# A change to a kernel

A Trainium2 kernel in raw Bass. Each change is traced through the code before it is run; then its result is given, and at the end why.

## The inputs

The reference program's inputs, by name, type and shape:

~~~text
x: float32 [6250, 64]
src: int32 [206250]
dst: int32 [206250]
edge_type_8: int32 [206250]
edge_weight: float32 [206250]
L0_gnn_conv_W: float32 [4, 64, 64]
L0_gnn_conv_b: float32 [4, 64]
L0_gnn_att_W: float32 [4, 1, 128]
L0_gnn_conv_nw: float32 [4, 64]
L0_gnn_conv_nb: float32 [4, 64]
L0_gnn_hid_W: float32 [4, 64, 64]
L0_gnn_hid_b: float32 [4, 64]
L0_gnn_hid_nw: float32 [4, 64]
L0_gnn_hid_nb: float32 [4, 64]
L1_gnn_head_w: float32 [64]
L1_gnn_head_b: float32 [1]
L1_gnn_tail_w: float32 [64]
L1_gnn_tail_b: float32 [1]
L1_gnn_rel_w: float32 [8]
L2_gnn_W1_root: float32 [64, 64]
L2_gnn_W1_rel: float32 [64, 64]
L2_gnn_b1: float32 [64]
L2_gnn_W2_root: float32 [64, 64]
L2_gnn_W2_rel: float32 [64, 64]
L2_gnn_b2: float32 [64]
~~~

## The kernel

This version passes the check below. Parts that the changes do not touch are left out, as marked.

~~~python
from contextlib import ExitStack
import concourse.bass as bass
from concourse import mybir
F32 = mybir.dt.float32
BF16 = mybir.dt.bfloat16
U8 = mybir.dt.uint8
FP8 = mybir.dt.float8e4
I32 = mybir.dt.int32
U16 = mybir.dt.uint16
ALU = mybir.AluOpType
ACT = mybir.ActivationFunctionType
AX = mybir.AxisListType.X
P = 128
N = 6250
# ... lines 15 to 20 left out
TF = 1620
EP = P * TF
LAYERS = 4
NTYPES = 8
CH = 27
NCH = TF // CH
OR = 4
PB = 9
NBK = CH // PB
TC = 108
LO = 112
H1 = 7
# ... lines 33 to 38 stand in the diff
NREC = EP // KC
KCOL = -(-NREC // P)
NRB = 74
NDB = NRB // 2
UC = 8
GU = KC // UC
HC = 2 * UC
HS = P // HC
PART = 4
EVERY = PART // 4
# ... lines 49 to 51 left out
PHASES = [(1, 5), (5, 10), (10, NCH // OR)]
# ... lines 53 to 68 left out
assert NRB * P == E // KC + N and NDB % 2 == 1 and TF % CH == 0 and TF % TC == 0 and NCH % OR == 0
def gnn(nc, x_in, src, dst, etype, eweight, conv_W, conv_b, att_W, conv_nw, conv_nb, hid_W, hid_b, hid_nw, hid_nb,
        head_w, head_b, tail_w, tail_b, rel_w, W1_root, W1_rel, b1, W2_root, W2_rel, b2, out):
    with ExitStack() as ctx:
        def sb(name, shape, dt=F32):
            return ctx.enter_context(nc.sbuf_tensor(name, shape, dt))
        def sem(name):
            return ctx.enter_context(nc.semaphore(name))
# ... lines 77 to 82 left out
        digit_rows = dram("digit_rows", (3, TF, P), U8)
        onehots = dram("onehots", (NCH, P, CH * P), U8)
# ... lines 85 to 88 left out
        rel_d = dram("rel_d", (P, TF))
# ... lines 90 to 101 left out
        cont = space[:, 22600:24220]
# ... lines 103 to 122 left out
        lastc = sb("lastc", [P, 1])
        row_a = sb("row_a", [1, P])
        row_b = sb("row_b", [1, P + 1])
        rowc = sb("rowc", [1, 4, P])
        nextc = sb("nextc", [P, 1])
        carry = sb("carry", [P, 1])
# ... lines 129 to 154 left out
        VF = V[:, :, :].rearrange("p j f -> p (j f)")
        SQ = flats[:, :, :].rearrange("p a t -> p (a t)")[:, 0:NB * F].rearrange("p (j f) -> p j f", f=F)
        peF, zF = flats[:, 0, :], flats[:, 1, :]
        junk = VF[:, 1400:1400 + TF]
# ... lines 159 to 163 left out
        srcFi = view(0, TF, I32)
        dstFi = view(TF, TF, I32)
        srcF = view(2 * TF, TF)
        at = 4 * TF
# ... lines 168 to 170 left out
        digits8 = view(at, 3 * (TF // TC) * P // 4, U8).rearrange("p (k x) -> p k x", k=3); at += 3 * (TF // TC) * P // 4
        assert at <= 19360
        srcR = VF[0:TC, 0:(TF // TC) * P]
        dig = [arena[0:TC, at + i * (TF // TC) * P:at + (i + 1) * (TF // TC) * P] for i in range(3)]
        bcast = view(at + TT, OR * CH * P // 4, U8).rearrange("p (h e) -> p h e", h=OR)
        dstrows = view(0, NB * P, I32)
        assert at + TT + OR * CH * P // 4 <= 19360 and at + 3 * (TF // TC) * P <= 19360
# ... lines 178 to 209 left out
        etyI = view(3456, TF, I32)
        rel_of = view(3456 + TF, TF)
        rel_sum = view(3456 + 2 * TF, TF)
# ... lines 213 to 215 left out
        ohb = share(0, OR * CH * P // 4, U8).rearrange("p (h e) -> p h e", h=OR)
        ohr = view(0, OR * CH * P // 4, U8).rearrange("p (h e) -> p h e", h=OR)
        rowbox = share(3840, 3 * P).rearrange("p (h e) -> p h e", h=3)
        lo8 = share(6780, TF // 4, U8)
        padi = share(8400, P, I32)[0:16, :]
        signs = share(4224, TT)
        hi8 = share(6780 + TF // 4, TF // 4, U8)
        d16 = share(6780 + TF // 2, TF // 2, U16)
# ... lines 224 to 239 left out
        pb = [psum[:, i, :] for i in range(8)]
        tb = [pb[6], pb[7]]
        thirds = [psum[:, i, 0:3 * F].rearrange("p (k f) -> p f k", k=3) for i in range(2)]
        memz = sem("memz"); padz = sem("padz"); padded = sem("padded"); loaded = sem("loaded")
        consts = sem("consts"); identz = sem("identz")
        low_ready = sem("low_ready"); low_psum = sem("low_psum"); low_copied = sem("low_copied")
        low_stored = sem("low_stored")
        rows_ready = sem("rows_ready")
        w_psum = sem("w_psum")
# ... lines 249 to 255 stand in the diff
        xt_init = sem("xt_init"); heads_found = sem("heads_found"); ety_loaded = sem("ety_loaded")
        x_ready = sem("x_ready"); xt_psum = sem("xt_psum"); xt_copied = sem("xt_copied")
# ... lines 258 to 264 stand in the diff
        scan_ready = sem("scan_ready"); scan_stored = sem("scan_stored"); ends_gathered = [sem(f"ends_gathered{g}") for g in range(len(PARTS))]
# ... lines 266 to 279 stand in the diff
        w_kept = sem("w_kept"); codes_stored = sem("codes_stored"); w_stored = sem("w_stored"); w_split = sem("w_split"); w_first = sem("w_first"); w_rest = sem("w_rest"); cw_loaded = [sem("cw_loaded0"), sem("cw_loaded1")]
        hi_made = sem("hi_made"); codes_ready = sem("codes_ready"); hot_ready = sem("hot_ready")
        adj_psum = sem("adj_psum"); adj_made = sem("adj_made"); wgt_psum = sem("wgt_psum"); wgt_made = sem("wgt_made")
        mixed = sem("mixed"); rowt_ready = sem("rowt_ready"); slot_rows = sem("slot_rows"); slots_copied = sem("slots_copied")
        spot_ready = sem("spot_ready"); spotted = sem("spotted"); summed = sem("summed"); half_summed = sem("half_summed")
        adj_stored = [sem("adj_stored0"), sem("adj_stored1")]
        ones_back = sem("ones_back"); split_ready = sem("split_ready"); adj_loaded = [sem("adj_loaded0"), sem("adj_loaded1")]
        cast_act = sem("cast_act"); cast_dve = sem("cast_dve"); applied = sem("applied"); row_ready = sem("row_ready")
        place_ready = sem("place_ready"); placed = sem("placed"); merged = sem("merged")
# ... lines 289 to 297 left out
        def _(sp):
# ... lines 299 to 317 left out
            with nc.allow_non_contiguous_dma(reason="columns of a few words"):
# ... lines 319 to 332 left out
                for tile, pad in ((srcFi, src_pad), (dstFi, dst_pad)):
                    sp.dma_start(tile, pad.rearrange("(p t) -> p t", t=TF)).then_inc(loaded, 16)
                sp.dma_start(prevc[1:P, :], dst_pad.rearrange("(p t) -> p t", t=TF)[0:P - 1, TF - 1:TF]).then_inc(loaded, 16)
            with nc.allow_non_contiguous_dma(reason="the first edge of every tile"):
                sp.dma_start(base_i, dst_pad[0:TT * P].rearrange("(t e) -> t e", e=P)[:, 0:1].rearrange("t a -> a t")).then_inc(tile_row, 16)
            sp.wait_ge(keyz, 1)
            with nc.allow_non_contiguous_dma(reason="the first edge of every chunk"):
# ... lines 340 to 348 left out
            rows_of = [digit_rows[k].rearrange("(c t) e -> c (t e)", t=CH) for k in range(3)]
# ... lines 350 to 353 left out
            for h in range(OR):
                digits_in(h, slice(h, h + 1))
            sp.wait_ge(enc_ready, 3)
            for tile, full in ((lo8, lo_d), (hi8, hi_d), (d16, d16_d)):
                sp.dma_start(full.rearrange("(p t) -> p t", t=TF), tile).then_inc(enc_stored, 16)
            sp.wait_ge(next_ready, 1)
            sp.dma_start(nextc[0:P - 1, :], cont[1:P, 0:1]).then_inc(next_loaded, 16)
            sp.wait_ge(heads_zero, 1)
            sp.dma_start(heads_d.rearrange("(p t) a -> p (t a)", t=TF), zF).then_inc(heads_loaded, 16)
            with sp.Fori(1, NCH // OR) as i:
                for h in range(OR):
                    sp.wait_ge(oh_made, i * OR + (h + 1 - OR))
                    sp.sem_inc(sp_ok, 1)
                    sp.dma_start(onehots[bass.ds(i * OR + (h - OR), 1)].rearrange("a p e -> (a p) e"), ohb[:, h, :]).then_inc(oh_saved[h], 16)
                    digits_in(h, bass.ds(i * OR + h, 1))
            for h in range(OR):
                sp.wait_ge(oh_made, NCH - OR + 1 + h)
                sp.dma_start(onehots[NCH - OR + h], ohb[:, h, :]).then_inc(oh_saved[h], 16)
            sp.wait_ge(enc_stored, 48)
            sp.dma_start(rec_d[:, 0:KC], lo_d.rearrange("(c e) -> c e", e=KC)).then_inc(rec_stored, 16)
            sp.dma_start(rec_d[:, KC:2 * KC], hi_d.rearrange("(c e) -> c e", e=KC)).then_inc(rec_stored, 16)
            sp.dma_start(rec_d[:, 2 * KC:4 * KC].bitcast(U16), d16_d.rearrange("(c e) -> c e", e=KC)).then_inc(rec_stored, 16)
            def pick_loads(k):
                for h in range(OR):
                    if k == 1:
# ... lines 379 to 389 stand in the diff
            def scan_out(n, tile):
                sp.wait_ge(scan_ready, n + 1)
                sp.dma_start(scans_d.rearrange("(p t) a -> p (t a)", t=TF), tile).then_inc(scan_stored, 16)
# ... lines 393 to 399 stand in the diff
                    with nc.allow_non_contiguous_dma(reason="columns of halves of blocks"):
                        for table, halves in ((slot_rec, half_rec), (slot_dst, half_dst)):
                            for b in range(2):
                                for w in range(2):
                                    sp.dma_start(halves[KC * b:KC * b + KC, w:NRB:2], table[KC * w:KC * w + KC, b:NRB:2]).then_inc(half_moved, 16)
                if k == 1:
                    sp.wait_ge(code_read, CODES)
                    for n in range(2):
                        for which, tile in ((0, loT), (1, hiT)):
                            sp.dma_start(cw_d[n, :, :, which * P:(which + 1) * P].rearrange("d p x -> p d x"),
                                         tile.rearrange("p (d x) -> p d x", x=P)).then_inc(codes_stored, 16)
                if k == 2:
# ... lines 412 to 415 left out
                    sp.dma_start(etyI, ety_pad.rearrange("(p t) -> p t", t=TF)).then_inc(ety_loaded, 16)
                if k == 3:
                    sp.wait_ge(rel_w_ready, 1)
                    sp.dma_start(rel_d, rel_sum).then_inc(tile_saved, 16)
            whole, tail = node_dram(x_in)
            sp.wait_ge(x_ready, 2 * LAYERS + 1)
            sp.dma_start(V[:, 0:NB - 1, :], whole).then_inc(x_back, 16)
            sp.dma_start(V[0:LAST, NB - 1, :], tail).then_inc(x_back, 16)
            sp.wait_ge(x_ready, 2 * LAYERS + 2)
# ... lines 425 to 431 stand in the diff
                for b in range(2):
                    for w in range(2):
                        sp.dma_start(denom[KC * w:KC * w + KC, b:NRB:2], denom_half[KC * b:KC * b + KC, w:NRB:2]).then_inc(denom_moved, 16)
            for q in range(NWT):
                sp.wait_ge(w_split, q + 1)
                lo, hi = 4 * q, min(4 * q + 4, NDB)
                sp.dma_start(cw_d[0, lo:hi, :, 2 * P:5 * P].rearrange("d p x -> p d x"),
                             w_cols[:, lo * HS:hi * HS, :, :].rearrange("p (d t) k c -> p d (t k c)", t=HS)).then_inc(w_rest if q else w_first, 16)
            def codes_in(n):
# ... lines 441 to 447 left out
            def pair(n, i, h, more=True):
                if n == 0:
                    for b in range(2):
                        sp.wait_ge(adj_made, i * (4 * GU) + (2 * h + b + 1) * GU)
                        sp.sem_inc(sp_ok, 1)
                        at = slice(4 * i + 2 * h + b, 4 * i + 2 * h + b + 1) if isinstance(i, int) else bass.ds(i * 4 + (2 * h + b), 1)
                        sp.dma_start(adj_d[at].rearrange("b p x -> (b p) x"), adj[:, b, :, :].rearrange("p a s -> p (a s)")).then_inc(adj_stored[b], 16)
                if more:
                    sp.wait_ge(hot_ready, i * (2 * HS) + (n * NDB * HS + (h + 1) * HS))
                    sp.sem_inc(sp_ok, 1)
                    at = slice(2 * i + h + 2, 2 * i + h + 3) if isinstance(i, int) else bass.ds(i * 2 + (h + 2), 1)
                    sp.dma_start(cw[:, h, :], cw_d[n, at].rearrange("d p x -> (d p) x")).then_inc(cw_loaded[h], 16)
            def pairs(n):
                with sp.Fori(0, NDB // 2 - 1) as i:
# ... lines 462 to 469 left out
            def apply_loads(n):
# ... lines 471 to 478 left out
                with sp.Fori(1, NRB // 2) as i:
                    for h in range(2):
                        sp.wait_ge(cast_act, i * 2 + (n * NRB - 1 + h))
                        sp.wait_ge(cast_dve, i * 2 + (n * NRB - 1 + h))
                        sp.sem_inc(sp_ok, 1)
                        sp.dma_start(adj8[:, h, :], adj_d[bass.ds(i * 2 + h, 1)].rearrange("b p x -> (b p) x")).then_inc(adj_loaded[h], 16)
# ... lines 485 to 490 left out
            sp.dma_start(V[:, :, :], x_d.rearrange("(j p) f -> p j f", p=P)).then_inc(x_back, 16)
# ... lines 492 to 499 left out
        def _(pool):
# ... lines 501 to 516 left out
            for j in range(NB):
                nc.gpsimd.indirect_dma_start(out=dstrows[:, j * P:(j + 1) * P], out_offset=None,
                                             in_=dst_pad.rearrange("(t e) -> t e", e=P),
                                             in_offset=bass.IndirectOffsetOnAxis(ap=starts[:, j:j + 1], axis=0)).then_inc(drows, 16)
            def scatter_heads(n):
                pool.wait_ge(spread_ready, n + 1)
                pool.wait_ge(heads_found, 1)
                pool.wait_ge(heads_loaded, 16 * (n + 1))
                for j in range(HI):
                    nc.gpsimd.indirect_dma_start(out=heads_d, out_offset=bass.IndirectOffsetOnAxis(ap=heads_at[0:LO, j:j + 1], axis=0),
                                                 in_=spread[0:LO, j:j + 1], in_offset=None).then_inc(heads_done, 16)
            def gather_ends(n, stored):
                pool.wait_ge(scan_stored, 16 * stored)
                for g, (lo, hi) in enumerate(PARTS):
                    for j in range(lo, hi):
                        nc.gpsimd.indirect_dma_start(out=gath[:, j:j + 1], out_offset=None, in_=scans_d,
                                                     in_offset=bass.IndirectOffsetOnAxis(ap=ends[:, j:j + 1], axis=0)).then_inc(ends_gathered[g], 16)
            def gather_chunks(out, table, each):
                for b in range(NRB):
                    nc.gpsimd.indirect_dma_start(out=out[:, b * each:(b + 1) * each], out_offset=None, in_=table,
                                                 in_offset=bass.IndirectOffsetOnAxis(ap=half_rec[:, b:b + 1], axis=0)).then_inc(
                                                     rec_rows if table is rec_d else weight_rows[b // 8], 16)
# ... lines 539 to 556 left out
        def _(act):
            act.wait_ge(memz, 3)
            for c in range(TF // TC):
                act.wait_ge(low_psum, c + 1)
                nc.scalar.copy(srcR[:, c * P:(c + 1) * P], tb[c % 2][0:TC, 0:P]).then_inc(low_copied, 1)
# ... lines 562 to 564 left out
            def copy_xt(e):
                for g in range(NXG):
                    n = min(4, NB - 4 * g) * P
                    act.wait_ge(xt_psum, e * NXG + g + 1)
                    nc.scalar.copy(xT[0:F, g * 512:g * 512 + n], tb[g % 2][0:F, 0:n]).then_inc(xt_copied, 1)
# ... lines 570 to 592 left out
            for k in range(LAYERS):
# ... lines 594 to 597 left out
                if k == 1:
                    act.wait_ge(rec_rows, 16 * NRB)
                    nc.scalar.copy(lo_row.rearrange("p (b e) -> p b e", e=KC), rec_lo).then_inc(lo_rows, 1)
# ... lines 601 to 612 left out
            def pair(n, i, h, unit=True, mix=True, put=True):
                D = i * 2 + (n * NDB + h)
                fixed = isinstance(i, int)
                for k in range(2 * GU):
# ... lines 617 to 630 left out
                    if put and k == 0:
                        act.wait_ge(slot_rows, D - 1)
                        if n == 0:
                            two = slice(4 * i + 2 * h - 4, 4 * i + 2 * h - 2) if fixed else bass.ds(i * 4 + (2 * h - 4), 2)
# ... lines 635 to 641 left out
            def weighted_sum(n):
                pair(n, 0, 0, mix=False, put=False)
                pair(n, 0, 1, put=False)
                with act.Fori(1, NDB // 2) as i:
# ... lines 646 to 661 left out
            for n in range(2):
# ... lines 663 to 668 left out
                with act.Fori(1, NRB // 4) as q:
# ... lines 670 to 678 left out
        def _(pe):
# ... lines 680 to 691 left out
            for c in range(TF // TC):
                if c >= 2:
                    pe.wait_ge(low_copied, c - 1)
                nc.tensor.transpose(tb[c % 2][0:TC, 0:P], srcF[:, c * TC:(c + 1) * TC], ident[:, :]).then_inc(low_psum, 1)
            pe.wait_ge(low_copied, TF // TC)
# ... lines 697 to 700 left out
            def transpose_x(e):
                pe.wait_ge(x_ready, e + 1 if e < 2 * LAYERS else e + 2)
                for g in range(NXG):
                    if e or g >= 2:
                        pe.wait_ge(xt_copied, e * NXG + g - 1)
                    for j in range(4 * g, min(4 * g + 4, NB)):
                        mm = nc.tensor.transpose(tb[g % 2][0:F, (j - 4 * g) * P:(j - 4 * g + 1) * P], X[:, j, :], ident[:, :])
# ... lines 708 to 714 left out
            def chunk_from(rows, h):
                for b in range(NBK):
                    for t in range(PB):
                        c = (b * PB + t) * P
                        for r in range(3):
                            mm = nc.tensor.matmul(pb[(h % 2) * NBK + b][:, t * HI:(t + 1) * HI], rows[:, h, c:c + P].bitcast(FP8),
                                                  table[:, r, :], start=(r == 0), stop=(r == 2))
                mm.then_inc(pick_psum, 1)
            def first_pick():
                pe.wait_ge(table_ready, 1)
                for h in range(OR):
                    pe.wait_ge(oh_made, h + 1)
                    if h >= 2:
                        pe.wait_ge(pick_read, h - 1)
                    chunk_from(ohb, h)
                for phase, (lo, hi) in enumerate(PHASES):
                    with pe.Fori(lo, hi) as i:
                        for h in range(OR):
                            pe.wait_ge(oh_made, i * OR + (h + 1))
                            pe.wait_ge(pick_read, i * OR + (h - 1))
                            pe.sem_inc(pe_ok, 1)
                            chunk_from(ohb, h)
                    if phase == 1:
                        pe.wait_ge(rp_ready, 2)
                        nc.tensor.transpose(tb[0][0:NB, 0:P], small[:, 2, :], ident[:, :]).then_inc(rp_psum, 1)
                        pe.wait_ge(rp_loaded, 32)
                        nc.tensor.transpose(tb[1][:, 0:NB], rowbox[0:NB, 1, :],
                                            ident[0:NB, 0:NB]).then_inc(en_psum, 1)
                        nc.tensor.transpose(tb[1][0:LO, P:P + HI], rowbox[0:HI, 2, 0:LO], ident[0:HI, 0:HI]).then_inc(en_psum, 1)
                        pe.wait_ge(last_ready, 1)
                        nc.tensor.transpose(tb[0][0:1, 0:P], lastc[:, :], ident[:, :]).then_inc(row_psum, 1)
                        pe.wait_ge(last_ready, 2)
                        nc.tensor.transpose(tb[0][0:1, 0:P], lastc[:, :], ident[:, :]).then_inc(row_psum, 1)
            def pick(k):
                pe.wait_ge(table_ready, k + 1)
                for h in range(OR):
# ... lines 751 to 767 stand in the diff
                        pe.wait_ge(mm_read, n * NMG + g - 5)
                    for j in range(8 * g, min(8 * g + 8, NB)):
                        o = pb[g % 6][:, (j - 8 * g) * F:(j - 8 * g + 1) * F]
                        mm = nc.tensor.matmul(o, xT[0:F + 1, j * P:(j + 1) * P], weights, start=True, stop=more is None)
                        if more is not None:
                            mm = nc.tensor.matmul(o, acc[0:F, j * P:(j + 1) * P], more, start=False, stop=True)
                    mm.then_inc(mm_psum, 1)
            def slots():
                pe.wait_ge(key_onehot, 1)
# ... lines 777 to 784 left out
            def codes():
                pe.wait_ge(lo_rows, 1)
                pe.wait_ge(hi_rows, 1)
                for g in range(CODES):
                    if g >= 4:
                        pe.wait_ge(code_read, g - 3)
                    row = lo_row if g % 2 == 0 else hi_row
                    for q in range(8 * (g // 2), min(8 * (g // 2) + 8, NDB)):
                        mm = nc.tensor.transpose(pb[g % 4].bitcast(BF16)[:, (q % 8) * P:(q % 8 + 1) * P], row[:, q * P:(q + 1) * P], ident_bf[:, :])
# ... lines 794 to 806 left out
                pe.wait_ge(wt_split, (n + 1) * NWT)
            for k in range(LAYERS):
                if k == 0:
                    pe.wait_ge(bb_copied, 4)
                transpose_x(2 * k)
                if k == 0:
                    pe.wait_ge(xt_init, 2)
                scalars(k)
                if k == 0:
# ... lines 816 to 822 stand in the diff
                if k == 1:
                    codes()
                if k == 2:
                    weights(0)
                transpose_x(2 * k + 1)
                products(k, hidT[:, k, :])
# ... lines 829 to 835 stand in the diff
                u = i * (4 * GU) + (n * NDB * 2 * GU + h * 2 * GU + k + 1)
                hot = i * (2 * HS) + (n * NDB * HS + h * HS + k // 2 + 1)
                early = k if isinstance(i, int) and n + i + h == 0 else 2
                ring = (k // 2) % 2
                if n == 0:
                    if k % 2 == 0:
                        pe.wait_ge(codes_ready, hot)
                    if early >= 1:
                        pe.wait_ge(adj_made, u - 1)
# ... lines 845 to 863 left out
            def pair(n, i, h, unit=True, mix=True, put=True):
                D = i * 2 + (n * NDB + h)
                M = F + 1 if n == 0 else F
                for k in range(2 * GU):
# ... lines 868 to 878 left out
                    if mix and k < MIXED:
                        if k == 0:
                            pe.wait_ge(wgt_made, i * (4 * GU) + (n * NDB * 2 * GU + h * 2 * GU))
                            if n or not isinstance(i, int) or 2 * i + h > 1:
# ... lines 883 to 922 left out
            def blocks(n):
# ... lines 924 to 926 left out
                with pe.Fori(1, NRB // 4) as q:
# ... lines 928 to 954 left out
        def _(dve):
            count = [0]
            def link(ins):
                count[0] += 1
                ins.then_inc(link_done, 1)
                dve.wait_ge(link_done, count[0])
# ... lines 961 to 974 left out
            link(nc.vector.tensor_copy(zF, dstFi))
            link(nc.vector.tensor_copy(prevf[:, :], prevc[:, :]))
            link(nc.vector.tensor_tensor(cont[:, 1:TF], zF[:, 1:TF], zF[:, 0:TF - 1], ALU.is_equal))
            link(nc.vector.tensor_tensor(cont[:, 0:1], zF[:, 0:1], prevf[:, :], ALU.is_equal))
# ... lines 979 to 981 left out
            nc.vector.memset(row_a[:, :], 0.0).then_inc(x_ready, 1)
            dve.wait_ge(low_copied, TF // TC)
            whole, tmp, tmq = dig
            link(nc.vector.tensor_scalar(whole, srcR, 0.25, 1.0 / LO, ALU.add, ALU.mult))
            link(nc.vector.tensor_copy(tmp.bitcast(I32), whole))
            link(nc.vector.tensor_copy(whole, tmp.bitcast(I32)))
            link(nc.vector.scalar_tensor_tensor(tmp, whole, -float(LO), srcR, ALU.mult, ALU.add))
            link(nc.vector.tensor_scalar(tmq, tmp, 0.0, None, ALU.is_lt))
            link(nc.vector.scalar_tensor_tensor(tmp, tmq, float(LO), tmp, ALU.mult, ALU.add))
# ... lines 991 to 997 left out
            nc.vector.tensor_copy(d16, zF).then_inc(enc_ready, 1)
# ... lines 999 to 1002 left out
            nc.vector.memset(zF, 0.0).then_inc(heads_zero, 1)
# ... lines 1004 to 1007 left out
            link(nc.vector.tensor_scalar(reset[:, :], cont[:, :], CAP, None, ALU.mult))
# ... lines 1009 to 1016 left out
            link(nc.vector.scalar_tensor_tensor(digit[:, :], edge_of[:, 0:1], -float(LO), iota_col[:, :], ALU.mult, ALU.add))
            link(nc.vector.scalar_tensor_tensor(digit[:, :], edge_of[:, 1:2], -float(LO + H2), digit[:, :], ALU.mult, ALU.add))
            link(nc.vector.tensor_scalar(edge_of[:, :], edge_of[:, :], BELOW, None, ALU.mult))
            for r in range(2):
                link(nc.vector.tensor_scalar(other[:, r, :], other[:, r, :], 0.0, edge_of[:, r:r + 1], ALU.not_equal, ALU.mult))
            link(nc.vector.tensor_tensor(other[:, 2, :], other[:, 0, :], other[:, 1, :], ALU.add))
            def table_of(k):
# ... lines 1024 to 1026 left out
                link(nc.vector.scalar_tensor_tensor(rest[:, 2, :], pqs[:, :, 0], is_lo[:, 0:1], other[:, 2, :], ALU.mult, ALU.add))
# ... lines 1028 to 1032 left out
            def pick_of(at, h):
                banks = psum[:, h * NBK:(h + 1) * NBK, 0:PB * HI].rearrange("p b (t a) -> p b t a", a=HI)
                nc.vector.tensor_reduce(peF[:, at].rearrange("p (b t) -> p b t", t=PB), banks, AX, ALU.max).then_inc(pick_read, 1)
            def columns(h):
                nc.vector.tensor_scalar(ohb[:, h, :], bcast[:, h, :], digit[:, 0:1], ONE_FP8, ALU.is_equal,
                                        ALU.mult).then_inc(oh_made, 1)
            def first_rows():
                dve.wait_ge(counted, NB)
                link(nc.vector.tensor_scalar(small[:, 1, :], small[:, 0, :], 0.5, TT / 2.0 - 1.0, ALU.mult, ALU.add))
# ... lines 1042 to 1044 left out
            def row_bounds():
                dve.wait_ge(drows, 16 * NB)
                for j in range(NB):
                    link(nc.vector.tensor_scalar(junk[:, 0:P], dstrows[:, j * P:(j + 1) * P], node_id[:, j:j + 1], None, ALU.is_lt,
                                                 ALU.add, accum_out=small[:, 0, j:j + 1]))
                link(nc.vector.scalar_tensor_tensor(small[:, 2, :], small[:, 1, :], float(P), small[:, 0, :], ALU.mult, ALU.add))
                link(nc.vector.tensor_scalar(small[:, 3, :], node_id[:, :], float(-N), 0.0, ALU.add, ALU.max))
                link(nc.vector.tensor_tensor(small[:, 2, :], small[:, 2, :], small[:, 3, :], ALU.add))
                nc.vector.memset(row_b[:, 0:1], 0.0).then_inc(rp_ready, 1)
                link(nc.vector.tensor_reduce(lastc[:, :], cont[:, :], AX, ALU.min))
                dve.wait_ge(rp_psum, 1)
                nc.vector.tensor_copy(rowbox[0:NB, 0, :], tb[0][0:NB, 0:P]).then_inc(rp_copied, 1)
                dve.wait_ge(en_psum, 2)
                nc.vector.tensor_copy(heads_at[0:LO, :], tb[1][0:LO, P:P + HI]).then_inc(heads_found, 1)
                link(nc.vector.tensor_scalar(small[:, 4, :], tb[1][:, 0:NB], -1.0, None, ALU.add))
                link(nc.vector.tensor_copy(ends[:, :], small[:, 4, :]))
                nc.vector.memset(row_b[:, :], 0.0).then_inc(last_ready, 1)
                dve.wait_ge(row_psum, 1)
                link(nc.vector.tensor_copy(rowc[:, 0, :], tb[0][0:1, 0:P]))
                link(nc.vector.tensor_scalar(rowc[:, 1, :], rowc[:, 0, :], CAP, None, ALU.mult))
                link(nc.vector.tensor_scalar(rowc[:, 2, :], rowc[:, 0, :], 1.0, CAP, ALU.subtract, ALU.mult))
                dve.wait_ge(next_loaded, 16)
                link(nc.vector.tensor_reduce(lastc[:, :], cont[:, 1:TF], AX, ALU.min))
                nc.vector.tensor_tensor(lastc[:, :], lastc[:, :], nextc[:, :], ALU.min).then_inc(last_ready, 1)
                dve.wait_ge(row_psum, 2)
                link(nc.vector.tensor_scalar(rowc[:, 3, :], tb[0][0:1, 0:P], 1.0, CAP, ALU.subtract, ALU.mult))
            def first_pick():
                for h in range(OR):
# ... lines 1073 to 1076 left out
                    else:
                        dve.wait_ge(pick_psum, h)
                        pick_of(slice((h - 1) * CH, h * CH), (h - 1) % 2)
                for phase, (lo, hi) in enumerate(PHASES):
                    with dve.Fori(lo, hi) as i:
                        for h in range(OR):
# ... lines 1083 to 1085 left out
                            dve.wait_ge(pick_psum, i * OR + h)
                            pick_of(bass.ds(i * (OR * CH) + (h - 1) * CH, CH), (h - 1) % 2)
# ... lines 1088 to 1091 left out
                dve.wait_ge(pick_psum, NCH)
                pick_of(slice((NCH - 1) * CH, NCH * CH), (NCH - 1) % 2)
                dve.wait_ge(pick_read, NCH)
# ... lines 1095 to 1097 left out
            def scale_rows(lo, hi):
                norm_parts[0] += 1
                total, root, fits, inv = (small[:, r, lo:hi] for r in range(4))
                nc.vector.memset(row_a[:, 0:1], 0.0).then_inc(square_me, 1)
# ... lines 1102 to 1106 left out
                link(nc.vector.tensor_scalar(total, total, 1.0 / F, EPS * DOWN, ALU.mult, ALU.add))
                link(nc.vector.tensor_tensor(total, total, inv, ALU.mult))
                link(nc.vector.tensor_tensor(total, total, inv, ALU.mult))
                link(nc.vector.tensor_scalar(total, total, -0.5, 1.5, ALU.mult, ALU.add))
                link(nc.vector.tensor_tensor(inv, inv, total, ALU.mult))
                link(nc.vector.scalar_tensor_tensor(inv, inv, DOWN ** 0.5, fits, ALU.mult, ALU.mult))
            def rmsnorm(l, which, lo, hi):
# ... lines 1114 to 1117 left out
                link(nc.vector.tensor_tensor(v, v, bc(small[:, 3, :], lo, hi), ALU.mult))
                link(nc.vector.tensor_tensor(v, v, w, ALU.mult))
                ins = nc.vector.tensor_tensor(X[:, lo:hi, :], v, b, ALU.add)
                if hi == NB:
                    ins.then_inc(x_ready, 1)
                else:
                    link(ins)
            def layernorm():
                link(nc.vector.tensor_reduce(small[:, 4, :], V[:, :, :], AX, ALU.add))
                link(nc.vector.tensor_scalar(small[:, 4, :], small[:, 4, :], 1.0 / F, None, ALU.mult))
# ... lines 1128 to 1154 stand in the diff
            def weights(n):
                def columns_of(q):
                    return slice(4 * q * P, min(4 * q + 4, NDB) * P)
                def mask(q):
                    cols = columns_of(q)
                    dve.wait_ge(weight_rows[q], 32 * (min(8 * q + 8, NRB) - 8 * q))
                    nc.vector.scalar_tensor_tensor(wrow[:, cols], hi_row[:, cols], NOROW / 2, wrow[:, cols], ALU.is_lt, ALU.mult).then_inc(wt_masked, 1)
                    dve.wait_ge(wt_masked, q + 1)
                    each = wrow[:, cols].rearrange("p (c e) -> p c e", e=KC)
                    ins = nc.vector.tensor_reduce(denom_half[:, 8 * q:min(8 * q + 8, NRB)], each, AX, ALU.add)
# ... lines 1165 to 1191 left out
            def slots():
                dve.wait_ge(key_loaded, 32)
                dve.wait_ge(enc_stored, 48)
                for h in range(OR):
                    dve.wait_ge(oh_saved[h], 16 * (NCH // OR))
# ... lines 1197 to 1219 left out
                link(nc.vector.tensor_tensor_scan(run[:, 2, :], onesc, run[:, 1, :], 0.0, ALU.mult, ALU.add))
# ... lines 1221 to 1224 left out
                dve.wait_ge(slot_psum, 1)
                link(nc.vector.tensor_tensor(slot_rel[:, :], slot_dst[:, :], pb[5][:, 384:384 + NRB], ALU.subtract))
                link(nc.vector.tensor_copy(slot_base[:, :], slot_dst[0:1, :]))
            def relations():
                dve.wait_ge(ety_loaded, 16)
                for e in range(NTYPES):
                    link(nc.vector.tensor_scalar(rel_sum if e == 0 else rel_of, etyI, float(e), relw[:, e:e + 1], ALU.is_equal, ALU.mult))
                    if 0 < e < NTYPES - 1:
                        link(nc.vector.tensor_tensor(rel_sum, rel_sum, rel_of, ALU.add))
                nc.vector.tensor_tensor(rel_sum, rel_sum, rel_of, ALU.add).then_inc(rel_w_ready, 1)
# ... lines 1235 to 1243 stand in the diff
                dve.wait_ge(exp_ready, k + 1)
                link(nc.vector.scalar_tensor_tensor(peF, peF, TINY, peF, ALU.is_ge, ALU.mult))
                scan(2 * k + 1, zF, peF, reset[:, :], rowc[:, 1, :], ALU.min, ALU.add, 0.0).then_inc(scan_ready, 1)
                if k == 0:
                    slots()
                if k == 1:
                    dve.wait_ge(rec_rows, 16 * NRB)
                    dve.wait_ge(half_moved, 128)
                    hi3 = hi_row.rearrange("p (b e) -> p b e", e=KC)
                    link(nc.vector.tensor_tensor(hi3, rec_dst, half_dst[:, :].unsqueeze(2).to_broadcast([P, NRB, KC]), ALU.not_equal))
                    nc.vector.scalar_tensor_tensor(hi3, hi3, NOROW, rec_hi, ALU.mult, ALU.add).then_inc(hi_rows, 1)
# ... lines 1255 to 1258 left out
                for g, (lo, hi) in enumerate(PARTS):
# ... lines 1260 to 1264 left out
                    link(nc.vector.scalar_tensor_tensor(r, n, SATURATED, r, ALU.is_lt, ALU.mult))
                    link(nc.vector.tensor_tensor(v, x, bc(small[:, 5, :], lo, hi), ALU.mult))
# ... lines 1267 to 1269 left out
                for g in range(NMG):
                    lo, hi = 8 * g, min(8 * g + 8, NB)
                    dve.wait_ge(mm_psum, k * NMG + g + 1)
                    ins = nc.vector.scalar_tensor_tensor(V[:, lo:hi, :], pb[g % 6][:, 0:(hi - lo) * F].rearrange("p (j f) -> p j f", f=F),
                                                         0.0, X[:, lo:hi, :], ALU.max, ALU.add)
                    ins.then_inc(mm_read, 1)
                dve.wait_ge(mm_read, (k + 1) * NMG)
                rmsnorm(k, 2, 0, NB)
            dve.wait_ge(x_back, 32)
# ... lines 1279 to 1285 stand in the diff
            link(nc.vector.tensor_scalar(reset[:, :], cont[:, :], 1.0, CAP, ALU.subtract, ALU.mult))
            link(scan(2 * LAYERS + 1, zF, peF, reset[:, :], rowc[:, 2, :], ALU.add, ALU.max, -CAP))
            link(nc.vector.tensor_scalar(reset[:, 0:TF - 1], cont[:, 1:TF], 1.0, CAP, ALU.subtract, ALU.mult))
            link(nc.vector.tensor_scalar(reset[:, TF - 1:TF], nextc[:, :], 1.0, CAP, ALU.subtract, ALU.mult))
            link(scan(2 * LAYERS + 2, reset[:, :], peF, reset[:, :], rowc[:, 3, :], ALU.add, ALU.max, -CAP, back=1))
            link(nc.vector.tensor_tensor(zF, zF, reset[:, :], ALU.max))
            link(nc.vector.tensor_tensor(peF, peF, zF, ALU.subtract))
            nc.vector.tensor_scalar(peF, peF, 0.0, None, ALU.min).then_inc(logit_ready, 1)
            dve.wait_ge(exp_ready, LAYERS + 1)
            nc.vector.memset(row_a[:, :], 0.0).then_inc(scan_ready, 1)
# ... lines 1296 to 1299 left out
            def onehots_of_step(n, i, h, t):
# ... lines 1301 to 1308 left out
                if not (isinstance(i, int) and n + i + h == 0 and t < 2):
# ... lines 1310 to 1315 left out
                nc.vector.tensor_tensor(ohw[:, ring, :, :, :, :], each, three, ALU.mult).then_inc(hot_ready, 1)
            def pair(n, i, h, bases, unit=True, mix=True, put=True):
                D = i * 2 + (n * NDB + h)
                for t in range(HS):
                    if unit:
                        onehots_of_step(n, i, h, t)
                    if put and t == 2:
                        dve.wait_ge(spotted, D - 1)
                        M = F + 1 if n == 0 else F
                        for b in range(2):
                            win = acc[0:M, bass.ds(bases[2 * h + b], P)]
# ... lines 1327 to 1332 left out
                    if mix and t == 5:
                        for b in range(2):
                            block = bass.ds(i * 4 + (2 * h - 2 + b), 1) if not isinstance(i, int) else slice(4 * i + 2 * h - 2 + b, 4 * i + 2 * h - 1 + b)
                            ins = nc.vector.tensor_scalar(spot[:, 1 - h, b, :], iota_row[:, :], slot_rel[:, block], None, ALU.is_equal)
                        ins.then_inc(spot_ready, 1)
            def bases_of(i, count=4):
                return nc.values_load_multi_w_load_instructions(slot_base[0:1, bass.ds(i * 4 - 4, count)], engines=[mybir.EngineType.DVE],
                                                                min_val=0, max_val=N - 1)[1]
            def weighted_sum(n):
# ... lines 1342 to 1344 left out
                with dve.Fori(1, NDB // 2) as i:
# ... lines 1346 to 1355 left out
            def from_acc(n, scale):
                M = F + 1 if scale else F
                for g in range(NB // 7):
# ... lines 1359 to 1361 left out
                    if scale:
                        link(nc.vector.tensor_scalar(small[:, 5, lo:hi], p[:, :, F], LEAST, None, ALU.max))
                        link(nc.vector.reciprocal(small[:, 5, lo:hi], small[:, 5, lo:hi]))
                        nc.vector.tensor_tensor(V[:, lo:hi, :], p[:, :, 0:F], bc(small[:, 5, :], lo, hi), ALU.mult).then_inc(at_read, 1)
# ... lines 1366 to 1372 left out
            def block_step(n, q, r, before, load=True, row=True):
                if row and (before >= 2 or n):
# ... lines 1375 to 1378 left out
                if row and before >= 2:
# ... lines 1380 to 1382 left out
                if load:
                    if before >= 4 or n:
                        dve.wait_ge(placed, q * 4 + (n * NRB + r - 3))
                    nc.vector.tensor_scalar(place[:, r, :], iota_row[:, :], slot_rel[:, bass.ds(q * 4 + r, 1)], None,
                                            ALU.is_equal).then_inc(place_ready, 1)
                if before >= 3:
                    o = (r - 3) % 4
                    first = nc.vector.value_load(slot_base[0:1, bass.ds(q * 4 + (r - 3), 1)], min_val=0, max_val=N - 1)
                    dve.wait_ge(placed, q * 4 + (n * NRB + r - 2))
                    win = acc[0:F, bass.ds(first, WIN)]
                    nc.vector.tensor_tensor(win, pb[2 + o][0:F, 0:P], win, ALU.add).then_inc(merged, 1)
                    dve.wait_ge(merged, q * 4 + (n * NRB + r - 2))
            def blocks(n):
# ... lines 1396 to 1406 left out
                with dve.Fori(1, NRB // 4) as q:
                    for r in range(4):
                        block_step(n, q, r, 4)
                for r in range(5):
                    block_step(n, NRB // 4, r, 4, load=r < 2, row=r < 4)
                dve.wait_ge(merged, (n + 1) * NRB)
            for u in (1, 2):
                blocks(u - 1)
                if u == 2:
                    dve.wait_ge(x_back, 64)
# ... lines 1417 to 1425 left out
                if u == 1:
                    nc.vector.memset(row_a[:, :], 0.0).then_inc(x_ready, 1)
# ... lines 1428 to 1451 left out
~~~

## The check

Each version is built for the chip and then run in the instruction-level simulator with its race detector on. The run must end, and the outputs must be finite and agree with the reference within bounds. A version can fail by a data race, a semaphore race, a deadlock, NaN or inf, wrong values, a read of memory that it has not written, or a refusal by the build. The simulator fills memory that was never written with NaN and refuses most reads of bytes that still belong to an earlier tile. The race detector takes semaphore waits and drains, with what follows from them, as order. Queue order serves between TensorE's matmuls and transposes, except in the row-tile case below; on another engine it does not order a compute instruction's write after an earlier compute instruction's read, whatever the distance. It also counts as data races, when nothing orders them, two engines on one PSUM bank and 32-partition quadrant, reads included; two matmuls from different row tiles of one tiling mode into one bank and quadrant; and two Pool instructions in which different Q7 cores both read or both write the same 16 partitions, the cores being counted from each operand's start partition. A wait on an engine's compute instruction covers its earlier compute instructions. Most reads of SBUF or PSUM bytes last written under another tensor's name are refused, padding included.

## Change 1, to the kernel above

~~~diff
--- before.py
+++ after.py
@@ -33,6 +33,7 @@
 H2 = 8
 HI = H1 * H2
 BELOW = -2.0 ** 126
+MID = 40
 WIN = P
 KC = 64
 NCHUNK = TT * P // KC
@@ -249,7 +250,7 @@
         bb_psum = sem("bb_psum"); bb_copied = sem("bb_copied")
         tile_row = sem("tile_row"); drows = sem("drows"); rp_ready = sem("rp_ready"); rp_psum = sem("rp_psum")
         rp_copied = sem("rp_copied"); rp_stored = sem("rp_stored"); rp_loaded = sem("rp_loaded")
-        en_psum = sem("en_psum"); idx_ready_n = sem("idx_ready_n")
+        en_psum = sem("en_psum")
         tile_saved = sem("tile_saved")
         bc_loaded = [sem(f"bc_loaded{h}") for h in range(OR)]
         oh_made = sem("oh_made"); oh_saved = [sem(f"oh_saved{h}") for h in range(OR)]
@@ -258,7 +259,7 @@
         pq_psum = sem("pq_psum"); table_ready = sem("table_ready"); spread_ready = sem("spread_ready")
         heads_done = sem("heads_done"); heads_loaded = sem("heads_loaded"); heads_zero = sem("heads_zero")
         oh_loaded = [sem(f"oh_loaded{h}") for h in range(OR)]
-        pick_psum = sem("pick_psum"); pick_read = sem("pick_read"); pick_mul = sem("pick_mul")
+        pick_psum = sem("pick_psum"); pick_read = sem("pick_read")
         last_ready = sem("last_ready"); row_psum = sem("row_psum"); crow_ready = sem("crow_ready")
         col_psum = sem("col_psum")
         logit_ready = sem("logit_ready"); exp_ready = sem("exp_ready")
@@ -266,14 +267,14 @@
         var_ready = sem("var_ready"); std_ready = sem("std_ready")
         mm_psum = sem("mm_psum"); mm_read = sem("mm_read")
         x_stored = sem("x_stored")
-        rel_w_ready = sem("rel_w_ready"); x_back = sem("x_back"); dve_ok = sem("dve_ok")
+        rel_w_ready = sem("rel_w_ready"); x_back = sem("x_back")
         square_me = sem("square_me"); squared = sem("squared"); next_ready = sem("next_ready"); next_loaded = sem("next_loaded"); half_ready = sem("half_ready"); counted = sem("counted"); pe_ok = sem("pe_ok"); sp_ok = sem("sp_ok"); digits_ready = sem("digits_ready")
         out_stored = sem("out_stored"); link_done = sem("link_done")
         at_psum = sem("at_psum"); at_read = sem("at_read")
         enc_ready = sem("enc_ready"); enc_stored = sem("enc_stored"); rec_stored = sem("rec_stored")
         keyz = sem("keyz"); key_loaded = sem("key_loaded"); key_onehot = sem("key_onehot"); key_psum = sem("key_psum")
         key_present = sem("key_present"); run_psum = sem("run_psum"); slot_ready = sem("slot_ready"); slot_psum = sem("slot_psum")
-        rec_ready = sem("rec_ready"); rec_rows = sem("rec_rows"); lo_rows = sem("lo_rows"); hi_rows = sem("hi_rows")
+        rec_rows = sem("rec_rows"); lo_rows = sem("lo_rows"); hi_rows = sem("hi_rows")
         code_psum = sem("code_psum"); code_read = sem("code_read")
         half_moved = sem("half_moved"); weight_rows = [sem(f"weight_rows{q}") for q in range(NWT)]; wt_psum = sem("wt_psum"); wt_split = sem("wt_split")
         wt_masked = sem("wt_masked"); denom_ready = sem("denom_ready"); denom_moved = sem("denom_moved"); denom_put = sem("denom_put")
@@ -379,11 +380,15 @@
                         sp.wait_ge(oh_saved[h], 16 * (NCH // OR))
                     sp.wait_ge(pick_psum, k * NCH - (OR - 1 - h))
                     sp.dma_start(ohr[:, h, :], onehots[h]).then_inc(oh_loaded[h], 16)
-                with sp.Fori(1, NCH // OR) as i:
-                    for h in range(OR):
-                        sp.wait_ge(pick_psum, i * OR + (k * NCH - (OR - 1 - h)))
-                        sp.sem_inc(sp_ok, 1)
-                        sp.dma_start(ohr[:, h, :], onehots[bass.ds(i * OR + h, 1)].rearrange("a p e -> (a p) e")).then_inc(oh_loaded[h], 16)
+                def more_loads(lo, hi):
+                    with sp.Fori(lo, hi) as i:
+                        for h in range(OR):
+                            sp.wait_ge(pick_psum, i * OR + (k * NCH - (OR - 1 - h)))
+                            sp.sem_inc(sp_ok, 1)
+                            sp.dma_start(ohr[:, h, :], onehots[bass.ds(i * OR + h, 1)].rearrange("a p e -> (a p) e")).then_inc(oh_loaded[h], 16)
+                more_loads(1, MID // OR)
+                heads_in(k)
+                more_loads(MID // OR, NCH // OR)
             def heads_in(n):
                 sp.wait_ge(heads_done, ENDS_PER * (n + 1))
                 sp.dma_start(zF, heads_d.rearrange("(p t) a -> p (t a)", t=TF)).then_inc(heads_loaded, 16)
@@ -393,7 +398,8 @@
             for k in range(LAYERS):
                 if k:
                     pick_loads(k)
-                heads_in(k)
+                else:
+                    heads_in(0)
                 scan_out(k, zF)
                 if k == 0:
                     sp.wait_ge(slot_ready, 1)
@@ -425,7 +431,6 @@
             sp.wait_ge(tile_saved, 16)
             sp.dma_start(relF, rel_d).then_inc(x_back, 16)
             pick_loads(LAYERS)
-            heads_in(LAYERS)
             scan_out(LAYERS, peF)
             sp.wait_ge(denom_ready, 1)
             with nc.allow_non_contiguous_dma(reason="columns of halves of blocks"):
@@ -751,17 +756,33 @@
                     pe.wait_ge(oh_loaded[h], 16 * ((k - 1) * (NCH // OR) + 1))
                     pe.wait_ge(pick_read, k * NCH - 1 + h)
                     chunk_from(ohr, h)
-                with pe.Fori(1, NCH // OR) as i:
+                def next_chunk(i, h):
+                    pe.wait_ge(oh_loaded[h], i * 16 + 16 * ((k - 1) * (NCH // OR) + 1))
+                    pe.wait_ge(pick_read, i * OR + (k * NCH - 1 + h))
+                    if not isinstance(i, int):
+                        pe.sem_inc(pe_ok, 1)
+                    chunk_from(ohr, h)
+                with pe.Fori(1, MID // OR) as i:
                     for h in range(OR):
-                        pe.wait_ge(oh_loaded[h], i * 16 + 16 * ((k - 1) * (NCH // OR) + 1))
-                        pe.wait_ge(pick_read, i * OR + (k * NCH - 1 + h))
-                        pe.sem_inc(pe_ok, 1)
-                        chunk_from(ohr, h)
-            def carries(n, back=0):
+                        next_chunk(i, h)
+                for h in range(2):
+                    next_chunk(MID // OR, h)
+                carry_row(2 * k)
+                for h in range(2, OR):
+                    next_chunk(MID // OR, h)
+                carry_column(2 * k)
+                with pe.Fori(MID // OR + 1, NCH // OR) as i:
+                    for h in range(OR):
+                        next_chunk(i, h)
+            def carry_row(n):
                 pe.wait_ge(last_ready, n + 3)
                 nc.tensor.transpose(tb[0][0:1, 0:P], lastc[:, :], ident[:, :]).then_inc(row_psum, 1)
+            def carry_column(n, back=0):
                 pe.wait_ge(crow_ready, n + 1)
                 nc.tensor.transpose(tb[1][:, 0:1], row_b[0:1, back:P + back], ident[0:1, 0:1]).then_inc(col_psum, 1)
+            def carries(n, back=0):
+                carry_row(n)
+                carry_column(n, back)
             def products(n, weights, more=None):
                 for g in range(NMG):
                     if g >= 6:
@@ -816,7 +837,8 @@
                     first_pick()
                 else:
                     pick(k)
-                carries(2 * k)
+                if k == 0:
+                    carries(0)
                 carries(2 * k + 1)
                 if k == 0:
                     slots()
@@ -829,7 +851,7 @@
             transpose_x(2 * LAYERS)
             scalars(LAYERS)
             pick(LAYERS)
-            for n in range(3):
+            for n in range(1, 3):
                 carries(2 * LAYERS + n, back=int(n == 2))
             weights(1)
             def products_of_unit(n, i, h, k):
@@ -1128,27 +1150,43 @@
                 link(nc.vector.tensor_tensor(V[:, :, :], V[:, :, :], bc(small[:, 4, :], 0, NB), ALU.subtract))
                 scale_rows(0, NB)
                 nc.vector.tensor_tensor(X[:, :, :], V[:, :, :], bc(small[:, 3, :], 0, NB), ALU.mult).then_inc(x_ready, 1)
+            def way(a, back):
+                return a[:, ::-1] if back else a
+            def scan_rows(data, factors, op0, op1, first, back=0):
+                link(nc.vector.tensor_tensor_scan(junk, way(factors, back), way(data, back), first, op0, op1))
+                nc.vector.tensor_copy(lastc[:, :], junk[:, TF - 1:TF]).then_inc(last_ready, 1)
+            def scan_carries(n, row, op0, op1, first, back=0):
+                dve.wait_ge(row_psum, n + 3)
+                link(nc.vector.tensor_copy(row_a[:, :], tb[0][0:1, 0:P]))
+                link(nc.vector.memset(row_b[:, P:P + 1] if back else row_b[:, 0:1], first))
+                nc.vector.tensor_tensor_scan(way(row_b[:, 1 - back:P + 1 - back], back), way(row, back), way(row_a[:, :], back), first, op0,
+                                             op1).then_inc(crow_ready, 1)
+            def scan_on(n, tile, data, factors, op0, op1, back=0):
+                dve.wait_ge(col_psum, n + 1)
+                link(nc.vector.tensor_copy(carry[:, :], tb[1][:, 0:1]))
+                return nc.vector.tensor_tensor_scan(way(tile, back), way(factors, back), way(data, back), carry[:, 0:1], op0, op1)
+            def scan(n, tile, data, factors, row, op0, op1, first, back=0):
+                scan_rows(data, factors, op0, op1, first, back)
+                scan_carries(n, row, op0, op1, first, back)
+                return scan_on(n, tile, data, factors, op0, op1, back)
             def pick(k):
                 table_of(k)
                 base = k * NCH
-                with dve.Fori(0, NCH // 2) as i:
+                def two_picks(i):
                     for h in range(2):
                         dve.wait_ge(pick_psum, i * 2 + (base + h + 1))
-                        pick_of(bass.ds(i * (2 * CH) + h * CH, CH), h)
+                        pick_of(slice((2 * i + h) * CH, (2 * i + h + 1) * CH) if isinstance(i, int) else bass.ds(i * (2 * CH) + h * CH, CH), h)
+                with dve.Fori(0, MID // 2) as i:
+                    two_picks(i)
+                dve.wait_ge(heads_loaded, 16 * (k + 2))
+                scan_rows(zF, cont[:, :], ALU.mult, ALU.add, 0.0)
+                two_picks(MID // 2)
+                scan_carries(2 * k, rowc[:, 0, :], ALU.mult, ALU.add, 0.0)
+                two_picks(MID // 2 + 1)
+                link(scan_on(2 * k, zF, zF, cont[:, :], ALU.mult, ALU.add))
+                with dve.Fori(MID // 2 + 2, NCH // 2) as i:
+                    two_picks(i)
                 dve.wait_ge(pick_read, base + NCH)
-            def scan(n, tile, data, factors, row, op0, op1, first, back=0):
-                def way(a):
-                    return a[:, ::-1] if back else a
-                link(nc.vector.tensor_tensor_scan(junk, way(factors), way(data), first, op0, op1))
-                nc.vector.tensor_copy(lastc[:, :], junk[:, TF - 1:TF]).then_inc(last_ready, 1)
-                dve.wait_ge(row_psum, n + 3)
-                link(nc.vector.tensor_copy(row_a[:, :], tb[0][0:1, 0:P]))
-                link(nc.vector.memset(row_b[:, P:P + 1] if back else row_b[:, 0:1], first))
-                nc.vector.tensor_tensor_scan(way(row_b[:, 1 - back:P + 1 - back]), way(row), way(row_a[:, :]), first, op0,
-                                             op1).then_inc(crow_ready, 1)
-                dve.wait_ge(col_psum, n + 1)
-                link(nc.vector.tensor_copy(carry[:, :], tb[1][:, 0:1]))
-                return nc.vector.tensor_tensor_scan(way(tile), way(factors), way(data), carry[:, 0:1], op0, op1)
             def spread_heads(n, event):
                 dve.wait_ge(heads_loaded, 16 * (event + 2))
                 link(scan(n, zF, zF, cont[:, :], rowc[:, 0, :], ALU.mult, ALU.add, 0.0))
@@ -1235,9 +1273,9 @@
             for k in range(LAYERS):
                 if k == 0:
                     first_pick()
+                    spread_heads(0, 0)
                 else:
                     pick(k)
-                spread_heads(2 * k, k)
                 link(nc.vector.tensor_tensor(peF, peF, zF, ALU.add))
                 link(nc.vector.scalar_tensor_tensor(peF, peF, 0.2, peF, ALU.mult, ALU.max))
                 nc.vector.tensor_scalar(peF, peF, TOP, None, ALU.min).then_inc(logit_ready, 1)
@@ -1279,7 +1317,6 @@
             link(nc.vector.tensor_tensor(V[:, :, :], V[:, :, :], X[:, :, :], ALU.add))
             layernorm()
             pick(LAYERS)
-            spread_heads(2 * LAYERS, LAYERS)
             dve.wait_ge(x_back, 48)
             link(nc.vector.tensor_tensor(peF, peF, zF, ALU.add))
             link(nc.vector.tensor_tensor(peF, peF, relF, ALU.add))
~~~

### Trace

**Step 1. The hunks in order.**
- `MID = 40` is added. Here NCH = 1620 // 27 = 60, OR = 4, NBK = 3.
- The semaphores `idx_ready_n`, `pick_mul`, `dve_ok` and `rec_ready` are removed.
- SP: `pick_loads` splits its loop at 10 and runs `heads_in(k)` between the halves; the outer `heads_in` calls remain only for k = 0.
- PE: `pick` unrolls trip 10 and puts `carry_row(2 * k)` and `carry_column(2 * k)` in it (tb[0], tb[1], `row_psum`, `col_psum`). `carries(2 * k)` stays for k = 0 only, and the last group becomes `range(1, 3)`.
- DVE: `scan` is cut into `scan_rows`, `scan_carries` and `scan_on`. `pick` runs them between chunks 39 and 44. `spread_heads` stays for k = 0 only.

**Step 2. Removed names.** No printed line outside the declarations uses the four names. Left-out lines cannot be checked. The builder would fail only on a use that is not printed.

**Step 3. SP loads.** Take k = 1. The prologue loads chunks 0 to 3. `more_loads(1, 10)` at i = 1, h = 0 waits pick_psum ≥ 4 + 57 = 61, so chunk 0 has been consumed before its slot is refilled. At i = 9, h = 3 it waits ≥ 96 and loads chunk 39. Then `heads_in(1)` waits `heads_done` and issues the load of zF. It does not wait for that load, so SP goes on: i = 10, h = 0 waits ≥ 97, chunk 36 done. The last, i = 14, h = 3, waits ≥ 116 and loads chunk 59. Each slot receives 15 increments of 16 per layer, as before. `heads_in` is defined after `pick_loads` but before its first call, so the closure resolves.

**Step 4. Can `heads_done` hang SP in the middle?** It comes from `scatter_heads(k)`, which waits `spread_ready` k+1, `heads_found`, and `heads_loaded` 16(k+1). The last is met by `heads_in(k-1)`, already issued. The place of the `spread_ready` increment is left out, and so is Pool's sequence around `scatter_heads`. In the printed code nothing on that path needs a chunk beyond 39. A Pool wait for the whole pick ahead of the scatter would be an unseen line.

**Step 5. The meeting of PE and DVE, k = 1 (base 60).** DVE's loop i = 0..19 reads chunks 0..39, so pick_read reaches 100.
- PE chunk 40 waits pick_read ≥ 40 + 60 - 1 = 99, and chunk 41 waits 100. Both are met without any later DVE work. PE then stops in `carry_row(2)` on last_ready ≥ 5.
- DVE waits heads_loaded 48 (initial load, heads_in(0), heads_in(1)), runs `scan_rows`, and raises last_ready: two from `row_bounds`, scans 0 and 1, now 5. PE transposes, row_psum = 5.
- DVE `two_picks(20)` waits pick_psum 101 and 102: chunks 40 and 41 were issued before `carry_row`. pick_read becomes 102.
- PE chunk 42 waits 101, chunk 43 waits 102. Met.
- DVE `scan_carries(2)` waits row_psum ≥ 5 and gives crow_ready 3. PE `carry_column(2)` waits crow_ready ≥ 3.
- DVE `two_picks(21)` waits 103 and 104, chunks 42 and 43, issued before `carry_column`. `scan_on` waits col_psum ≥ 3.
- PE `Fori(11, 15)` covers 44..59; DVE `Fori(22, 30)` covers 44..59. Chunk 44 waits pick_read 103; 104 is reached.

No cycle appears. For k = 4, n = 8: last_ready ≥ 11, then carries 9 and 10 from `range(1, 3)`. The counts stay consecutive.

**Step 6. Static and dynamic indices.** With an int, `slice((2 * i + h) * CH, ...)` for i = 20 is 1080:1107, chunk 40. The last trip, i = 29, h = 1, begins at 59·27 = 1593 and ends at 1620 = TF. Banks: chunk parity equals h parity on both sides, 0–2 or 3–5. The `link` calls stand outside every `Fori`, so the Python count still matches.

**Step 7. PSUM tb[0] and tb[1] in the middle of a pick.** Chunks use banks 0–5, tb is 6 and 7, so the transposes do not touch open groups. Could ACT still be reading tb from `copy_xt`, or someone reading `scalars` output? PE's `carry_row` waits for a DVE increment that follows `heads_loaded`, which follows the scatter and hence spread; PE itself passed `table_ready`. Neither can precede consumption of the transposed X. DVE's copy of tb[0] is followed by PE writing tb[1], another bank; tb[0] is next written only after a later `last_ready`. The K = 1 transpose into tb[1] shares no bank with full-row matmuls then in flight.

**Step 8. zF overwritten earlier by DMA.** Who last used zF? The previous layer's store in `scan_out`, and SQ, which aliases both flats. Pool's `gather_ends` waits `scan_stored` for the store; its place before the next scatter is in left-out lines, but the attention rows that the scatter depends on come from gathered ends. The SQ users precede `x_ready`, transpose, table, and pick_psum ≥ 36 + 60k, which SP has waited. During the pick DVE writes only peF until heads_loaded. The Trainium skill's DMA page says completion shows only at the full semaphore count; DVE waits the whole 16(k+2), one load in flight.

**Step 9. junk in V while chunks go on.** `scan_rows` writes VF[:, 1400:3020]. PE reads `ohr` (arena) and `table`, whose storage is left out. `row_bounds` writes junk[:, 0:P], but its call site lies in the left-out lines, so it decides little. The live rmsnorm reads of V end in `x_ready`, which PE's transposes wait for before any pick. At LAYERS the V loads are waited with x_back 32, and layernorm's result is in X. relF's load was already unordered against the old scan's writes, so an overlap there would have been reported.

**Step 10. DVE hazards inside the split scan.** The Trainium skill's Vector page states that back-to-back order does not make a same-engine read safe. junk is linked before the lastc copy. lastc is overwritten only after an earlier row_psum wait. row_a's copy and row_b's memset are linked; row_b's old reader, PE, is covered by the earlier col_psum wait; carry is linked. zF's in-place scan follows the linked reading scan and is itself linked. peF is closed by the final `dve.wait_ge(pick_read, base + NCH)`.

**Step 11. Arithmetic of the split.** `scan_rows(zF, cont, mult, add, 0.0)` passes data and factors in the old order to the instruction; `way(a, 0)` is the plain view. With back=1 the slice 0:128 is reversed and the memset hits column 128, as before. Values stay the same, and peF + zF is added only after both finish.

**Step 12. Weighing.** The riskiest new access is the early load of zF with its scan between chunks; `dve.wait_ge(heads_loaded, 16 * (k + 2))` closes the read. The hand-off of step 5 is balanced. What remains is unseen: Pool's order and `table`'s place. The forecast is a pass.

Verdict before the run: it passes the check (chance of passing: 88 in 100).

### Result

The version passed the check. It also gave the right result on a Trainium2 chip.

## Why change 1 passed

A near version deadlocked:

~~~text
DeadlockException: Deadlock detected!
simulate(): machine quiescent with 30 timeline(s) still parked — deadlock:
  core 0 I-1582: parked on SemWait { wait: SyncWait { sync_type: semaphore, id: 157, ant_name: Some("scan_stored"), wait_mode: sem_ge_imm, wait_value: Some(32), wait_reg: None }, receive_overhead_ns: 8 }
  core 0 I-266: parked on SemWait { wait: SyncWait { sync_type: semaphore, id: 148, ant_name: Some("pick_psum"), wait_mode: sem_ge_reg, wait_value: None, wait_reg: Some("SP_tmp_263") }, receive_overhead_ns: 0 }
[cut]
~~~

From that version to this one:

~~~diff
--- before.py
+++ after.py
@@ -34,5 +34,5 @@
 HI = H1 * H2
 BELOW = -2.0 ** 126
-MID = 36
+MID = 40
 WIN = P
 KC = 64
@@ -381,9 +381,13 @@
                     sp.wait_ge(pick_psum, k * NCH - (OR - 1 - h))
                     sp.dma_start(ohr[:, h, :], onehots[h]).then_inc(oh_loaded[h], 16)
-                with sp.Fori(1, NCH // OR) as i:
-                    for h in range(OR):
-                        sp.wait_ge(pick_psum, i * OR + (k * NCH - (OR - 1 - h)))
-                        sp.sem_inc(sp_ok, 1)
-                        sp.dma_start(ohr[:, h, :], onehots[bass.ds(i * OR + h, 1)].rearrange("a p e -> (a p) e")).then_inc(oh_loaded[h], 16)
+                def more_loads(lo, hi):
+                    with sp.Fori(lo, hi) as i:
+                        for h in range(OR):
+                            sp.wait_ge(pick_psum, i * OR + (k * NCH - (OR - 1 - h)))
+                            sp.sem_inc(sp_ok, 1)
+                            sp.dma_start(ohr[:, h, :], onehots[bass.ds(i * OR + h, 1)].rearrange("a p e -> (a p) e")).then_inc(oh_loaded[h], 16)
+                more_loads(1, MID // OR)
+                heads_in(k)
+                more_loads(MID // OR, NCH // OR)
             def heads_in(n):
                 sp.wait_ge(heads_done, ENDS_PER * (n + 1))
@@ -395,5 +399,6 @@
                 if k:
                     pick_loads(k)
-                heads_in(k)
+                else:
+                    heads_in(0)
                 scan_out(k, zF)
                 if k == 0:
@@ -427,5 +432,4 @@
             sp.dma_start(relF, rel_d).then_inc(x_back, 16)
             pick_loads(LAYERS)
-            heads_in(LAYERS)
             scan_out(LAYERS, peF)
             sp.wait_ge(denom_ready, 1)
~~~

The place where the near version broke is SP's order. In `pick`, DVE stops at `dve.wait_ge(heads_loaded, 16 * (k + 2))` with chunks still unread. SP must therefore issue that load before any of its waits that can be met only after DVE goes past that stop. `heads_in(k)` between `more_loads(1, MID // OR)` and `more_loads(MID // OR, NCH // OR)` does so.

For k = 1 the first half's last wait is pick_psum ≥ 96, which needs no read past the forty chunks DVE takes before its stop.

The near version kept one load loop and put `heads_in` after `pick_loads`. With MID = 36, DVE stops for heads_loaded 48 with pick_read at 96. PE does chunks 36 and 37, so pick_psum is 98, and stops in the carry row. SP passes 97 and 98 and parks at i = 10, h = 2 on 99, with `heads_in(1)` behind it.

The message shows pick_psum parked on `SP_tmp_263`, a register wait as in that loop. It also shows scan_stored waiting for 32, the second store, likely Pool's gather, which SP never reaches. The message cuts the other timelines, so the cycle through DVE and PE is traced from the code.

The rule comes from the code: SP's waits block its later DMA issues. MID 36 against 40 alone does not explain the deadlock.

The trace in hindsight. The forecast was right. Steps 3 to 5 decided it: step 3 put `heads_in(1)` behind ≥ 96 and ahead of ≥ 97, and step 5 balanced the PE and DVE hand-off; 99, 100, 101, 102, 103, 5 and 48 all recount. No step's conclusion is false here; only the "initial load" in step 5 is misnamed, since that first `heads_loaded` increment belongs to SP's store of zF into `heads_d`, and the count stands. Step 12 ranked the early load of zF, with its scan, as the riskiest access; the near run shows that the load's place in SP's queue matters as much. Steps 4, 8 and 9 rested on left-out lines: Pool's order, the `spread_ready` increment, the gather before the scatter, and the storage of `table`. The pass settles these for the simulator, and the right result agrees on the chip.

To carry over. When a wait for a DMA moves into the middle of a pipelined loop on one engine, check that the issuing queue reaches that DMA before any wait needing the loop's later trips.
